# A change to a kernel

A Trainium2 kernel in raw Bass. Each change is traced through the code before it is run; then its result is given, and at the end why.

## The inputs

From the reference program:

~~~python
kernel_name = 'mk_macaron_d1_jaxref_r8_279c5a'
~~~

The reference program's inputs, by name, type and shape:

~~~text
L0_attn_x: float32 [4, 512, 128]
L0_attn_sink_bias: float32 []
L0_attn_Wq: float32 [128, 128]
L0_attn_bq: float32 [128]
L0_attn_Wk: float32 [32, 128]
L0_attn_bk: float32 [32]
L0_attn_Wv: float32 [32, 128]
L0_attn_bv: float32 [32]
L0_attn_Wo: float32 [128, 128]
L0_attn_bo: float32 [128]
L0_ffn_gate_w: float32 [8, 128]
L0_ffn_W1: float32 [8, 128, 512]
L0_ffn_b1: float32 [8, 512]
L0_ffn_W2: float32 [8, 512, 128]
L0_ffn_b2: float32 [8, 128]
L0_ffn_sW1: float32 [128, 512]
L0_ffn_sb1: float32 [512]
L0_ffn_sW2: float32 [512, 128]
L0_ffn_sb2: float32 [128]
~~~

## The kernel

This version passes the check below. Parts that the changes do not touch are left out, as marked.

~~~python
from collections import namedtuple
from contextlib import ExitStack
import concourse.bass as bass
from concourse import mybir
ALU = mybir.AluOpType
ACT = mybir.ActivationFunctionType
AX = mybir.AxisListType
F32 = mybir.dt.float32
F16 = mybir.dt.float16
BF16 = mybir.dt.bfloat16
P = 128
WS = 64.0
EPS = 1e-5
MASKED = -1e30
def macaron_kernel(nc, x_in, sink_in, wq_in, bq_in, wk_in, bk_in, wv_in, bv_in, wo_in, bo_in,
                   gate_in, w1_in, b1_in, w2_in, b2_in, sw1_in, sb1_in, sw2_in, sb2_in, out):
    NBLK, BT, D = x_in.shape
    E, _, F = w1_in.shape
    NE = E + 1
    TT = BT // P
    FC = F // P
    CH = NE * FC
    NU = 2 * NBLK
    KVD = wk_in.shape[0]
    HD = 16
    G = KVD // HD
    HG = D // HD // G
    WIN = 32
    STRIPS = BT // WIN
    HS = STRIPS // 2
    KW = 2 * WIN
    VC = HD + 2
    ZB, HB = 3, 3
    H32 = 4
    assert D == P and CH % ZB == 0 and NE % HB == 0 and CH % H32 == 0
    with ExitStack() as ctx:
        def sb(name, shape, dt=F32):
            return ctx.enter_context(nc.sbuf_tensor(name, shape, dt))
        def sem(name):
            return ctx.enter_context(nc.semaphore(name))
        z = ctx.enter_context(nc.psum_tensor("z", [P, ZB, BT], F32))
        y = ctx.enter_context(nc.psum_tensor("y", [P, 2, BT], F32))
        m = ctx.enter_context(nc.psum_tensor("m", [P, 3, BT], F32))
        x = sb("x", [P, NU, TT, D])
        w1_raw, w2_raw = sb("w1_raw", [P, NE, F]), sb("w2_raw", [P, NE, F])
        w1_hi, w1_lo = sb("w1_hi", [P, NE, FC, P], F16), sb("w1_lo", [P, NE, FC, P], F16)
        w2_hi, w2_lo = sb("w2_hi", [P, NE, FC, D], F16), sb("w2_lo", [P, NE, FC, D], F16)
        b1 = sb("b1", [P, NE, FC])
        xt_hi, xt_lo = sb("xt_hi", [P, NU, BT], F16), sb("xt_lo", [P, NU, BT], F16)
        h32 = sb("h32", [P, H32, BT])
        h_hi, h_lo = sb("h_hi", [P, HB, FC, BT], F16), sb("h_lo", [P, HB, FC, BT], F16)
        ident, ident16, identb = sb("ident", [P, P]), sb("ident16", [P, P], F16), sb("identb", [P, P], BF16)
        gate_raw = sb("gate_raw", [E, D])
        gate_hi, gate_lo = sb("gate_hi", [P, E], F16), sb("gate_lo", [P, E], F16)
        lg, dd, th, sel = (sb(n, [P, TT, E]) for n in ("lg", "dd", "th", "sel"))
        pair, cmp, before = sb("pair", [P, TT, E, E]), sb("cmp", [P, TT, E, E]), sb("before", [P, E, E])
        rank, sl, top = sb("rank", [P, TT, E]), sb("sl", [P, TT, E]), sb("top", [P, TT])
        s_next, s_cur = sb("s_next", [P, TT, E]), sb("s_cur", [P, TT, E])
        c3 = sb("c3", [P, TT, 96], F16)
        c3t = sb("c3t", [96, BT], F16)
        b2_raw, b2_hi = sb("b2_raw", [96, D]), sb("b2_hi", [96, D], F16)
        b2_st = sb("b2_st", [96, D], F16)
        wq_raw, wk_raw, wo_raw = sb("wq_raw", [P, D]), sb("wk_raw", [P, D]), sb("wo_raw", [P, D])
        wo_perm, wv_raw = sb("wo_perm", [P, D]), sb("wv_raw", [KVD, D])
        AW = 3 * P + KVD
# ... lines 66 to 71 left out
        xres = sb("xres", [P, TT, D])
        q32, k32 = sb("q32", [P, BT]), sb("k32", [P, BT])
        q_hi, q_lo = sb("q_hi", [P, BT], F16), sb("q_lo", [P, BT], F16)
        k_hi, k_lo = sb("k_hi", [P, WIN + BT], F16), sb("k_lo", [P, WIN + BT], F16)
# ... lines 76 to 79 left out
        NS = G * HS
        mx, mxs = sb("mx", [P, NS]), sb("mxs", [P, NS])
        pe_ = sb("p_exp", [P, NS * KW + NS])
        pt_hi, pt_lo = sb("pt_hi", [P, G, HS // 2, P], F16), sb("pt_lo", [P, G, HS // 2, P], F16)
        den, rden = sb("den", [P, 2, HS // 2, G]), sb("rden", [P, 2, HS // 2, G])
        o32 = sb("o32", [P, HS, G, HD])
# ... lines 86 to 88 left out
        Norm = namedtuple("Norm", "stats mv ve rstd xn s_stats s_aggr s_var s_rstd s_xn s_t s_hi s_xt")
        def norm(n):
            return Norm(sb(n + "_stats", [P, TT, 6]), sb(n + "_mv", [P, TT, 2]), sb(n + "_ve", [P, TT]),
                        sb(n + "_rstd", [P, TT]), sb(n + "_xn", [P, TT, D]),
# ... lines 93 to 121 left out
        v_done, v32_done, v_hi_done, v_ready = sem("v_done"), sem("v32_done"), sem("v_hi_done"), sem("v_ready")
# ... lines 123 to 128 left out
        def slot(buf, u):
            if isinstance(u, int):
                return buf[:, u]
            view = buf[:, bass.ds(u, 1)]
            return view.rearrange("p a t d -> p (a t) d") if len(view.shape) == 4 else view.rearrange("p a t -> p (a t)")
        def wait(eng, s, value):
            if not isinstance(value, int) or value > 0:
                eng.wait_ge(s, value)
        def y_bank(e):
            return y[:, e % 2] if e < NE - 1 else m[:, 0]
        def strided(ap, offset, dims):
            return bass.AP(ap.tensor, offset, dims)
        STEPS = 9
        block = ctx.enter_context(nc.Block())
        @block.sync
        def _(sp):
            def load_x(b):
                sp.dma_start(x[:, b], x_in[b].rearrange("(t p) d -> p t d", p=P)).then_inc(x_loaded[b], 16)
            def load_w1(e):
                src = sw1_in if e == 0 else w1_in[e - 1]
                sp.dma_start(w1_raw[:, e], src).then_inc(w1_loaded[e], 16)
            def load_w2(e):
                src = sw2_in if e == 0 else w2_in[e - 1]
                sp.dma_start(w2_raw[:, e], src.rearrange("(p c) h -> p (c h)", c=FC)).then_inc(w2_loaded[e], 16)
            load_x(0)
            load_w1(0)
            sp.dma_start(b1[:, 0], sb1_in.rearrange("(p c) -> p c", c=FC)).then_inc(b1_loaded, 16)
            sp.dma_start(b1[:, 1:NE], b1_in.rearrange("e (p c) -> p e c", c=FC)).then_inc(b1_loaded, 16)
            load_w2(0)
            for e in range(1, NE):
# ... lines 159 to 237 left out
        def _(pe):
            def first_product(u, e, c):
                n = 4 * e + c
                if c == 0 and e == 0:
                    pe.wait_ge(pre.s_xt, u + 1)
                if c == 0 and isinstance(u, int) and u == 0:
                    pe.wait_ge(w1_split, e + 1)
                wait(pe, gelu_done, u * CH + n + 1 - ZB)
                bank = z[:, n % ZB, :]
                pe.matmul(bank, w1_hi[:, e, c, :], slot(xt_hi, u), start=True, stop=False)
                pe.matmul(bank, w1_hi[:, e, c, :], slot(xt_lo, u), start=False, stop=False)
                pe.matmul(bank, w1_lo[:, e, c, :], slot(xt_hi, u), start=False, stop=True).then_inc(z_ready, 1)
            def second_product(u, e, c):
                if c == 0:
                    if isinstance(u, int) and u == 0:
                        pe.wait_ge(w2_split, e + 1)
                    wait(pe, y_used, u * NE + e - (2 if e < 2 else 1))
                pe.wait_ge(h_ready, u * CH + 4 * e + c + 1)
                for t in range(TT):
                    cols = slice(t * P, (t + 1) * P)
                    hi, lo, to = h_hi[:, e % HB, c, cols], h_lo[:, e % HB, c, cols], y_bank(e)[:, cols]
                    pe.matmul(to, hi, w2_hi[:, e, c, :], start=(c == 0 and t == 0), stop=False, skip_group_check=True)
                    pe.matmul(to, hi, w2_lo[:, e, c, :], start=False, stop=False, skip_group_check=True)
                    last = pe.matmul(to, lo, w2_hi[:, e, c, :], start=False, stop=(c == FC - 1), skip_group_check=True)
                if e == 0 and c == FC - 1:
                    if isinstance(u, int) and u == 0:
                        pe.wait_ge(b2_ready, 1)
                    pe.wait_ge(c_used, u + 1)
                    for t in range(TT):
                        cols = slice(t * P, (t + 1) * P)
                        last = pe.matmul(y_bank(e)[:, cols], c3t[:, cols], b2_st[:, :], start=False, stop=True,
                                         skip_group_check=True)
                if c == FC - 1:
                    last.then_inc(y_ready, 1)
            def turn(n, count, bank):
                pe.wait_ge(n.s_xn, count)
                for t in range(TT):
                    last = pe.transpose(m[:, bank, t * P:(t + 1) * P], n.xn[:, t, :], ident[:, :])
                last.then_inc(n.s_t, 1)
            def three(to, a_hi, a_lo, b_hi, b_lo, start=True, stop=True):
                pe.matmul(to, a_hi, b_hi, start=start, stop=False, skip_group_check=True)
                pe.matmul(to, a_hi, b_lo, start=False, stop=False, skip_group_check=True)
                return pe.matmul(to, a_lo, b_hi, start=False, stop=stop, skip_group_check=True)
            def logits(v):
                pe.wait_ge(pre.s_xt, v + 1)
                if isinstance(v, int) and v == 0:
                    pe.wait_ge(gate_ready, 1)
                for t in range(TT):
                    cols = slice(t * P, (t + 1) * P)
                    last = three(m[:, 2, t * E:(t + 1) * E], slot(xt_hi, v)[:, cols], slot(xt_lo, v)[:, cols],
                                 gate_hi[:, :], gate_lo[:, :], start=(t == 0))
                last.then_inc(lg_ready, 1)
            def turn_c(v):
                pe.wait_ge(c_ready, v + 1)
                for t in range(TT):
                    last = pe.transpose(m[0:96, 2, t * 64:(t + 1) * 64].bitcast(F16), c3[:, t, :], ident16[:, :])
                last.then_inc(c_turned, 1)
            def turn_weights():
                pe.wait_ge(aw_loaded, 16 * (2 * G * HG + 7))
                pe.transpose(m[:, 0, 0:P], wq_raw[:, :], ident[:, :])
                pe.transpose(m[:, 0, P:2 * P], wk_raw[:, :], ident[:, :])
                pe.wait_ge(wo_ready, 1)
                pe.transpose(m[:, 0, 2 * P:3 * P], wo_perm[:, :], ident[:, :])
                pe.transpose(m[:, 0, 3 * P:AW], wv_raw[:, :], ident[0:KVD, 0:KVD]).then_inc(aw_turned, 1)
            def queries_keys(u):
                pe.wait_ge(att.s_xt, u)
                if isinstance(u, int) is False:
                    pe.wait_ge(aw_ready, 1)
                xh, xl = xa_hi[:, WIN:], xa_lo[:, WIN:]
                three(m[:, 0, :], aw_hi[:, 0:P], aw_lo[:, 0:P], xh, xl)
                three(m[:, 1, :], aw_hi[:, P:2 * P], aw_lo[:, P:2 * P], xh, xl).then_inc(qk_done, 1)
            def values(u):
                for j in range(HS):
                    for par in range(2):
                        at = slice(j * KW + par * WIN, j * KW + par * WIN + KW)
                        last = three(m[par * KW:(par + 1) * KW, 2, j * KVD:(j + 1) * KVD], xa_hi[:, at], xa_lo[:, at],
                                     aw_hi[:, 3 * P:AW], aw_lo[:, 3 * P:AW], start=(j == 0))
                last.then_inc(v_done, 1)
            def scores(u, hf):
                if hf == 0:
                    pe.wait_ge(q_ready, u)
                else:
                    pe.wait_ge(o_done, 2 * u - 1)
                for g in range(G):
                    pe.matmul(m[:, g, :], identb[:, :], win[:, hf:hf + HS, :].rearrange("p s k -> p (s k)"),
                              start=True, stop=False, skip_group_check=True)
                for i in range(HS):
                    s = hf * HS + i
                    for g in range(G):
                        r = slice(g * HG * HD, (g + 1) * HG * HD)
                        last = three(m[:, g, i * KW:(i + 1) * KW],
                                     qm_hi[r, s, :, :].rearrange("p h q -> p (h q)"),
                                     qm_lo[r, s, :, :].rearrange("p h q -> p (h q)"),
                                     k_hi[r, s * WIN:s * WIN + KW], k_lo[r, s * WIN:s * WIN + KW], start=False)
                last.then_inc(s_ready, 1)
            def turn_probs(u, hf):
                pe.wait_ge(exp_done, 2 * u - 1 + hf)
                for g in range(G):
                    for j in range(HS // 2):
                        at = g * HS * KW + j * 2 * KW
                        last = pe.transpose(m[:, g, j * P:(j + 1) * P], pe_[:, at:at + 2 * KW], ident[:, :])
                last.then_inc(p_turned, 1)
            def outputs(u, hf):
                pe.wait_ge(pt_ready, 2 * u - 1 + hf)
                if hf == 0:
                    pe.wait_ge(v_ready, u)
                for j in range(HS // 2):
                    for g in range(G):
                        for par in range(2):
                            r = slice(par * KW, (par + 1) * KW)
                            at = (j * G + g) * VC
                            jj = hf * (HS // 2) + j
                            last = three(m[:, par, at:at + VC], pt_hi[r, g, j, :], pt_lo[r, g, j, :],
                                         v_hi[r, jj, g, :], v_lo[r, jj, g, :], start=(j == 0 and g == 0))
                last.then_inc(pv_done, 1)
            def project(u):
                pe.wait_ge(ot_ready, 2 * u)
                for t in range(TT):
                    cols = slice(t * P, (t + 1) * P)
                    last = three(m[:, 1, cols], ot_hi[:, cols], ot_lo[:, cols],
                                 aw_hi[:, 2 * P:3 * P], aw_lo[:, 2 * P:3 * P], start=(t == 0))
                last.then_inc(out_ready, 1)
            def unit(u, first=False, attend=False, last=False):
                for s in range(NE):
                    for q in range(FC):
                        first_product(u, s, q)
                        if s > 0:
                            second_product(u, s - 1, q)
                        elif not first:
                            second_product(u - 1, NE - 1, q)
                        if attend:
                            if (s, q) == (2, 0):
                                turn(att, u, 1)
                            if (s, q) == (2, 2):
                                queries_keys(u)
                            if (s, q) == (2, 3):
                                values(u)
                            if (s, q) == (3, 2):
                                scores(u, 0)
                            if (s, q) == (4, 2):
                                turn_probs(u, 0)
                            if (s, q) == (5, 1):
                                outputs(u, 0)
                            if (s, q) == (5, 3):
                                scores(u, 1)
                            if (s, q) == (6, 3):
                                turn_probs(u, 1)
                            if (s, q) == (7, 2):
                                outputs(u, 1)
                            if (s, q) == (8, 1):
                                project(u)
                        if not last:
                            if (s, q) == (3, 3):
                                turn(pre, u + 2, 2)
                            if (s, q) == (4, 3):
                                logits(u + 1)
                            if (s, q) == (8, 0):
                                turn_c(u + 1)
                        if first:
                            if (s, q) == (0, 0):
                                logits(0)
                            if (s, q) == (1, 1):
                                turn_c(0)
                            if (s, q) == (7, 0):
                                turn_weights()
            pe.wait_ge(made, 3)
            pe.wait_ge(gate_loaded, 16)
            pe.transpose(m[:, 1, 0:E], gate_raw[:, :], ident[0:E, 0:E]).then_inc(gate_turned, 1)
            turn(pre, 1, 2)
            unit(0, first=True)
            with pe.Fori(1, NBLK + 1) as u:
                unit(u, attend=True)
            with pe.Fori(NBLK + 1, NU - 1) as u:
                unit(u)
            unit(NU - 1, last=True)
            for q in range(FC):
                second_product(NU - 1, NE - 1, q)
        @block.scalar
        def _(act):
            def gelu(u, e, c):
                n = 4 * e + c
                act.wait_ge(z_ready, u * CH + n + 1)
                wait(act, h_ready, u * CH + n + 1 - H32)
                bank, bias = z[:, n % ZB, :], b1[:, e, c:c + 1]
                op = act.activation(h32[:, n % H32, :], bank, ACT.Gelu, bias=bias, scale=1 / WS)
                if c < FC - 1:
                    op = act.activation(h_hi[:, e % HB, c, :], bank, ACT.Gelu, bias=bias, scale=1 / WS)
                op.then_inc(gelu_done, 1)
            def split_w1(e):
                act.wait_ge(w1_loaded[e], 16)
                act.activation(w1_hi[:, e], w1_raw[:, e].rearrange("h (p c) -> h c p", c=FC), ACT.Copy, scale=WS)\
                    .then_inc(w1_hi_done, 1)
            def split_w2(e):
                act.wait_ge(w2_loaded[e], 16)
                act.activation(w2_hi[:, e].rearrange("p c h -> p (c h)"), w2_raw[:, e], ACT.Copy, scale=WS)\
                    .then_inc(w2_hi_done, 1)
            def normed_hi(n, count, to, bank):
                act.wait_ge(n.s_t, count)
                act.activation(to, m[:, bank, :], ACT.Copy).then_inc(n.s_hi, 1)
            def tanh(v):
                act.wait_ge(gate_step, v * STEPS + STEPS - 1)
                act.activation(th[:, :, :], dd[:, :, :], ACT.Tanh).then_inc(th_ready, 1)
            def keep_c(v):
                act.wait_ge(c_turned, v + 1)
                act.activation(c3t[:, :], m[0:96, 2, 0:BT // 2].bitcast(F16), ACT.Copy).then_inc(c_used, 1)
            def unit(u, first=False, attend=False, last=False):
                for s in range(NE):
                    for q in range(FC):
                        gelu(u, s, q)
                        if attend:
                            if (s, q) == (2, 1):
                                normed_hi(att, u, xa_hi[:, WIN:], 1)
                            if (s, q) == (2, 3):
                                act.wait_ge(qk_done, u)
                                act.activation(q32[:, :], m[:, 0, :], ACT.Identity, bias=bq4[:, :], scale=0.25 / WS)
                                act.activation(k32[:, :], m[:, 1, :], ACT.Identity, bias=bk[:, :], scale=1 / WS)\
                                    .then_inc(q32_ready, 1)
                            for hf, at in enumerate([(4, 1), (6, 2)]):
                                if (s, q) == at:
                                    act.wait_ge(p_ready, 2 * u - 1 + hf)
                                    act.activation(pe_[:, :], pe_[:, :], ACT.Exp).then_inc(exp_done, 1)
                            for hf, at in enumerate([(4, 3), (7, 0)]):
                                if (s, q) == at:
                                    act.wait_ge(p_turned, 2 * u - 1 + hf)
                                    act.activation(pt_hi[:, :, :, :].rearrange("p g j k -> p g (j k)"), m[:, 0:2, :],
                                                   ACT.Copy).then_inc(pt_hi_done, 1)
                        if not last:
                            if (s, q) == (4, 0):
                                normed_hi(pre, u + 2, slot(xt_hi, u + 1), 2)
                            if (s, q) == (7, 1):
                                tanh(u + 1)
                            if (s, q) == (8, 1):
                                keep_c(u + 1)
                        if first:
                            if (s, q) == (0, 0):
                                split_w2(0)
                            if (s, q) == (0, 3):
                                tanh(0)
                            if (s, q) == (1, 2):
                                keep_c(0)
                            if q == 1 and s < NE - 1:
                                split_w1(s + 1)
                            if q == 3 and s < NE - 1:
                                split_w2(s + 1)
                            if (s, q) == (7, 1):
                                act.wait_ge(aw_turned, 1)
                                act.activation(aw_hi[:, :], m[:, 0, 0:AW], ACT.Copy, scale=WS).then_inc(aw_hi_done, 1)
                                act.activation(bq4[:, :], bq[:, :], ACT.Copy, scale=0.25).then_inc(aw_hi_done, 1)
            split_w1(0)
            act.wait_ge(gate_turned, 1)
            act.activation(gate_hi[:, :], m[:, 1, 0:E], ACT.Copy, scale=WS).then_inc(gate_hi_done, 1)
            normed_hi(pre, 1, slot(xt_hi, 0), 2)
            act.wait_ge(b1_loaded, 32)
            unit(0, first=True)
            act.wait_ge(aw_hi_done, 2)
            with act.Fori(1, NBLK + 1) as u:
                unit(u, attend=True)
            with act.Fori(NBLK + 1, NU - 1) as u:
                unit(u)
            unit(NU - 1, last=True)
        @block.vector
        def _(dve):
            def statistics(n, count, tokens):
                for t in range(TT):
                    op = dve.bn_stats(n.stats[:, t, :], tokens[:, t, :])
                op.then_inc(n.s_stats, 1)
            def variances(n, count):
                for t in range(TT):
                    op = dve.bn_aggr(n.mv[:, t, :], n.stats[:, t, :])
                op.then_inc(n.s_aggr, 1)
                dve.wait_ge(n.s_aggr, count)
                dve.tensor_scalar(n.ve[:, :], n.mv[:, :, 1], EPS, None, ALU.add).then_inc(n.s_var, 1)
            def normalize(n, count, tokens):
                dve.wait_ge(n.s_rstd, count)
                for t in range(TT):
                    op = dve.tensor_scalar(n.xn[:, t, :], tokens[:, t, :], n.mv[:, t, 0:1], n.rstd[:, t:t + 1],
                                           ALU.subtract, ALU.mult)
                op.then_inc(n.s_xn, 1)
            def normed_lo(n, count, to, hi, bank):
                dve.wait_ge(n.s_hi, count)
                dve.tensor_tensor(to, m[:, bank, :], hi, ALU.subtract).then_inc(n.s_xt, 1)
            def hidden(u, e, c):
                n = 4 * e + c
                dve.wait_ge(gelu_done, u * CH + n + 1)
                hi, src = h_hi[:, e % HB, c, :], h32[:, n % H32, :]
                if c == FC - 1:
                    dve.tensor_copy(hi, src).then_inc(h_hi_done, 1)
                    dve.wait_ge(h_hi_done, u * NE + e + 1)
                dve.tensor_tensor(h_lo[:, e % HB, c, :], src, hi, ALU.subtract).then_inc(h_ready, 1)
            def combine(u, e, final=False):
# ... lines 528 to 532 left out
                for t in range(TT):
                    scale = 0.5 / WS if e == 0 else s_cur[:, t, e - 1:e]
                    op = dve.scalar_tensor_tensor(tokens[:, t, :], y_bank(e)[:, t * P:(t + 1) * P], scale,
                                                  tokens[:, t, :], ALU.mult, ALU.add)
                    if final:
                        op.then_inc(last_tile, 1)
                if not final:
                    op.then_inc(y_used, 1)
            def router(v, step):
                if step > 0:
                    dve.wait_ge(gate_step, v * STEPS + step)
                if step == 0:
                    dve.wait_ge(lg_ready, v + 1)
                    op = dve.tensor_scalar(lg[:, :, :], m[:, 2, 0:TT * E].rearrange("p (t e) -> p t e", e=E),
                                           1 / WS, None, ALU.mult)
                if step == 1:
                    op = dve.tensor_tensor(pair[:, :, :, :], lg[:, :, :].unsqueeze(2).broadcast_to([P, TT, E, E]),
                                           lg[:, :, :].unsqueeze(3).broadcast_to([P, TT, E, E]), ALU.subtract)
                if step == 2:
                    op = dve.tensor_tensor(cmp[:, :, :, :], pair[:, :, :, :],
                                           before[:, :, :].unsqueeze(1).broadcast_to([P, TT, E, E]), ALU.is_ge)
                if step == 3:
                    op = dve.tensor_reduce(rank[:, :, :], cmp[:, :, :, :], AX.X, ALU.add)
                if step == 4:
                    op = dve.tensor_scalar(sel[:, :, :], rank[:, :, :], 1.5, 0.25 / WS, ALU.is_lt, ALU.mult)
                if step == 5:
                    op = dve.tensor_tensor(sl[:, :, :], sel[:, :, :], lg[:, :, :], ALU.mult)
                if step == 6:
                    op = dve.tensor_reduce(top[:, :], sl[:, :, :], AX.X, ALU.add)
                if step == 7:
                    op = dve.scalar_tensor_tensor(dd[:, :, :], top[:, :].unsqueeze(2).broadcast_to([P, TT, E]),
                                                  -2.0 * WS, lg[:, :, :], ALU.mult, ALU.add)
                if step == 8:
                    dve.wait_ge(th_ready, v + 1)
                    op = dve.scalar_tensor_tensor(s_next[:, :, :], th[:, :, :], 1.0, sel[:, :, :], ALU.add, ALU.mult)
                op.then_inc(gate_step, 1)
            def weights_c(v):
                dve.wait_ge(gate_step, v * STEPS + STEPS)
                dve.tensor_scalar(c3[:, :, 0:E], s_next[:, :, :], 2.0 * WS, None, ALU.mult).then_inc(c_step, 1)
                dve.wait_ge(c_step, v + 1)
                dve.scalar_tensor_tensor(c3[:, :, 32:32 + E], s_next[:, :, :], 2.0 * WS, c3[:, :, 0:E],
                                         ALU.mult, ALU.subtract)
                dve.tensor_copy(c3[:, :, 64:64 + E], c3[:, :, 0:E]).then_inc(c_ready, 1)
            def split_w1(e):
                dve.wait_ge(w1_hi_done, e + 1)
                dve.scalar_tensor_tensor(w1_lo[:, e], w1_raw[:, e].rearrange("h (p c) -> h c p", c=FC), WS,
                                         w1_hi[:, e], ALU.mult, ALU.subtract).then_inc(w1_split, 1)
            def split_w2(e):
                dve.wait_ge(w2_hi_done, e + 1)
                dve.scalar_tensor_tensor(w2_lo[:, e].rearrange("p c h -> p (c h)"), w2_raw[:, e], WS,
                                         w2_hi[:, e].rearrange("p c h -> p (c h)"), ALU.mult, ALU.subtract)\
                    .then_inc(w2_split, 1)
            def split_b2():
                dve.wait_ge(b2_loaded, 6 * 16)
                dve.tensor_scalar(b2_hi[:, :], b2_raw[:, :], WS, None, ALU.mult).then_inc(b2_step, 1)
                dve.wait_ge(b2_step, 1)
                dve.tensor_copy(b2_st[0:64, :], b2_hi[0:64, :])
                dve.scalar_tensor_tensor(b2_st[64:96, :], b2_raw[64:96, :], WS, b2_hi[64:96, :],
                                         ALU.mult, ALU.subtract).then_inc(b2_ready, 1)
            def split_qk(u):
                dve.wait_ge(q32_ready, u)
                dve.tensor_copy(q_hi[:, :], q32[:, :])
                dve.tensor_copy(k_hi[:, WIN:], k32[:, :]).then_inc(q_hi_done, 1)
                dve.wait_ge(q_hi_done, u)
                dve.tensor_tensor(q_lo[:, :], q32[:, :], q_hi[:, :], ALU.subtract)
                dve.tensor_tensor(k_lo[:, WIN:], k32[:, :], k_hi[:, WIN:], ALU.subtract).then_inc(q_split, 1)
            def mask_heads(u):
                dve.wait_ge(q_split, u)
                for src, to in ((q_hi, qm_hi), (q_lo, qm_lo)):
                    for h in range(HG):
                        op = dve.tensor_scalar(to[:, :, h, :], src[:, :].rearrange("p (s q) -> p s q", q=WIN),
                                               head[:, h:h + 1], None, ALU.mult)
                op.then_inc(q_ready, 1)
            def keep_values(u):
                dve.wait_ge(v_done, u)
                dve.scalar_tensor_tensor(v32[:, :, :], m[:, 2, 0:HS * KVD].rearrange("p (j c) -> p j c", c=KVD), 1 / WS,
                                         bv[:, :].unsqueeze(1).broadcast_to([P, HS, KVD]), ALU.mult, ALU.add)\
                    .then_inc(v32_done, 1)
                dve.wait_ge(v32_done, u)
                src = v32[:, :, :].rearrange("p j (g d) -> p j g d", d=HD)
                dve.tensor_copy(v_hi[:, :, :, 0:HD], src).then_inc(v_hi_done, 1)
                dve.wait_ge(v_hi_done, u)
                dve.tensor_tensor(v_lo[:, :, :, 0:HD], src, v_hi[:, :, :, 0:HD], ALU.subtract).then_inc(v_ready, 1)
            def softmax_max(u, hf):
                dve.wait_ge(s_ready, 2 * u - 1 + hf)
                dve.tensor_reduce(mx[:, :], m[:, 0:2, :].rearrange("p g (s k) -> p (g s) k", k=KW), AX.X, ALU.max)\
                    .then_inc(mx_done, 1)
                dve.wait_ge(mx_done, 2 * u - 1 + hf)
                dve.tensor_scalar(mxs[:, :], mx[:, :], sink[:, 0:1], None, ALU.max).then_inc(mxs_done, 1)
            def softmax_less_max(u, hf):
                dve.wait_ge(mxs_done, 2 * u - 1 + hf)
                dve.tensor_tensor(pe_[:, 0:NS * KW].rearrange("p (s k) -> p s k", k=KW),
                                  m[:, 0:2, :].rearrange("p g (s k) -> p (g s) k", k=KW),
                                  mxs[:, :].unsqueeze(2).broadcast_to([P, NS, KW]), ALU.subtract)
                dve.tensor_scalar(pe_[:, NS * KW:], mxs[:, :], -1.0, sink[:, 0:1], ALU.mult, ALU.add)\
                    .then_inc(p_ready, 1)
            def probs_lo(u, hf):
                dve.wait_ge(pt_hi_done, 2 * u - 1 + hf)
                dve.tensor_tensor(pt_lo[:, :, :, :].rearrange("p g j k -> p g (j k)"), m[:, 0:2, :],
                                  pt_hi[:, :, :, :].rearrange("p g j k -> p g (j k)"), ALU.subtract)\
                    .then_inc(pt_ready, 1)
            def outputs_norm(u, hf):
                n = 2 * u - 1 + hf
                pv = m[:, 0:2, 0:HS // 2 * G * VC].rearrange("p a (j g c) -> p a j g c", g=G, c=VC)
                dve.wait_ge(pv_done, n)
                dve.tensor_tensor(den[:, :, :, :], pv[:, :, :, :, HD],
                                  pe_[:, NS * KW:].rearrange("p (g j a) -> p a j g", a=2, g=G), ALU.add)\
                    .then_inc(den_done, 1)
                dve.wait_ge(den_done, n)
                dve.reciprocal(rden[:, :, :, :], den[:, :, :, :]).then_inc(rden_done, 1)
                dve.wait_ge(rden_done, n)
                for par in range(2):
                    op = dve.tensor_tensor(o32[:, par::2, :, :], pv[:, par, :, :, 0:HD],
                                           rden[:, par].unsqueeze(3).broadcast_to([P, HS // 2, G, HD]), ALU.mult)
                op.then_inc(o_done, 1)
            def outputs_turn(u, hf):
                n = 2 * u - 1 + hf
                cols = slice(hf * HS * WIN, (hf + 1) * HS * WIN)
                dve.wait_ge(o_done, n)
                dve.transpose(ot32[:, :], o32[:, :, :, :].rearrange("p s g d -> p (s g d)")).then_inc(ot_turned, 1)
                dve.wait_ge(ot_turned, n)
                dve.tensor_copy(ot_hi[:, cols], ot32[:, :]).then_inc(ot_hi_done, 1)
                dve.wait_ge(ot_hi_done, n)
                dve.tensor_tensor(ot_lo[:, cols], ot32[:, :], ot_hi[:, cols], ALU.subtract).then_inc(ot_ready, 1)
            def unit(u, first=False, attend=False, last=False):
                for s in range(NE):
                    for q in range(FC):
                        if attend and (s, q) == (1, 2):
                            dve.wait_ge(att.s_stats, u)
                        if not last and (s, q) == (3, 2):
                            dve.wait_ge(pre.s_stats, u + 2)
                        hidden(u, s, q)
                        if attend and (s, q) == (1, 2):
                            variances(att, u)
                        if not last and (s, q) == (3, 2):
                            variances(pre, u + 2)
                        if q == 0:
                            if s >= 2:
                                combine(u, s - 2)
                            elif not first:
                                combine(u - 1, NE - 2 + s)
                        if (s, q) == (1, 1):
                            wait(dve, y_used, u * NE)
                            dve.wait_ge(gate_step, (u + 1) * STEPS)
                            dve.tensor_copy(s_cur[:, :, :], s_next[:, :, :]).then_inc(s_cur_ready, 1)
                        if attend:
                            if (s, q) == (1, 1):
                                dve.wait_ge(y_used, u * NE)
                                dve.tensor_tensor(xres[:, :, :], slot(x, u - 1),
                                                  bo[:, :].unsqueeze(1).broadcast_to([P, TT, D]), ALU.add)
                                statistics(att, u, slot(x, u - 1))
                            if (s, q) == (1, 3):
                                normalize(att, u, slot(x, u - 1))
                            if (s, q) == (2, 1):
                                normed_lo(att, u, xa_lo[:, WIN:], xa_hi[:, WIN:], 1)
                            if (s, q) == (3, 0):
                                split_qk(u)
                            if (s, q) == (3, 1):
                                mask_heads(u)
                            if (s, q) == (3, 2):
                                keep_values(u)
                            for hf, at in enumerate([(3, 3), (6, 0)]):
                                if (s, q) == at:
                                    softmax_max(u, hf)
                            for hf, at in enumerate([(4, 0), (6, 1)]):
                                if (s, q) == at:
                                    softmax_less_max(u, hf)
                            for hf, at in enumerate([(4, 3), (7, 0)]):
                                if (s, q) == at:
                                    probs_lo(u, hf)
                            for hf, at in enumerate([(5, 2), (7, 3)]):
                                if (s, q) == at:
                                    outputs_norm(u, hf)
                            for hf, at in enumerate([(5, 3), (8, 0)]):
                                if (s, q) == at:
                                    outputs_turn(u, hf)
                            if (s, q) == (8, 2):
                                dve.wait_ge(out_ready, u)
                                dve.scalar_tensor_tensor(slot(x, u + NBLK - 1), m[:, 1, :].rearrange("p (t d) -> p t d", d=D),
                                                         1 / WS, xres[:, :, :], ALU.mult, ALU.add).then_inc(x_attended, 1)
                        if not last:
                            if (s, q) == (3, 1):
                                if first:
                                    dve.wait_ge(x_loaded[1], 16)
                                elif attend:
                                    for b in range(2, NBLK):
                                        dve.wait_ge(x_loaded[b], 16)
                                statistics(pre, u + 2, slot(x, u + 1))
                            if (s, q) == (3, 3):
                                normalize(pre, u + 2, slot(x, u + 1))
                            if (s, q) == (4, 1):
                                normed_lo(pre, u + 2, slot(xt_lo, u + 1), slot(xt_hi, u + 1), 2)
                            for step, at in enumerate([(5, 0), (5, 1), (5, 2), (5, 3), (6, 0), (6, 1), (6, 2), (6, 3), (7, 1)]):
                                if (s, q) == at:
                                    router(u + 1, step)
                            if (s, q) == (7, 2):
                                weights_c(u + 1)
                        if first:
                            if (s, q) == (0, 0):
                                split_w2(0)
                                for step in range(0, 3):
                                    router(0, step)
                            if (s, q) == (0, 1):
                                for step in range(3, 8):
                                    router(0, step)
                            if (s, q) == (0, 3):
                                router(0, 8)
                                weights_c(0)
                            if q == 1 and s < NE - 1:
                                split_w1(s + 1)
                            if q == 3 and s < NE - 1:
                                split_w2(s + 1)
                            if (s, q) == (1, 2):
                                split_b2()
                            if (s, q) == (6, 0):
                                dve.wait_ge(aw_loaded, 16 * (2 * G * HG + 7))
                                dve.tensor_copy(wo_perm[:, :].rearrange("p (h g d) -> p h g d", h=HG, g=G),
                                                wo_raw[:, :].rearrange("p (g h d) -> p h g d", h=HG, g=G))\
                                    .then_inc(wo_ready, 1)
                            if (s, q) == (7, 1):
                                dve.wait_ge(aw_hi_done, 1)
                                dve.scalar_tensor_tensor(aw_lo[:, :], m[:, 0, 0:AW], WS, aw_hi[:, :], ALU.mult,
                                                         ALU.subtract).then_inc(aw_ready, 1)
            dve.memset(b2_raw[:, :], 0.0).then_inc(b2_zero, 1)
            dve.memset(c3[:, :, :], 0.0).then_inc(dve_made, 1)
            dve.wait_ge(dve_made, 1)
            dve.memset(c3[:, :, E:E + 1], 1.0)
            dve.memset(c3[:, :, 64 + E:65 + E], 1.0)
            dve.memset(xa_hi[:, 0:WIN], 0.0)
            dve.memset(xa_lo[:, 0:WIN], 0.0)
            dve.memset(k_hi[:, 0:WIN], 0.0)
            dve.memset(k_lo[:, 0:WIN], 0.0)
# ... lines 765 to 783 left out
            with dve.Fori(1, NBLK + 1) as u:
                unit(u, attend=True)
            with dve.Fori(NBLK + 1, NU - 1) as u:
                unit(u)
            unit(NU - 1, last=True)
            combine(NU - 1, NE - 2)
            combine(NU - 1, NE - 1, final=True)
_INS = ["L0_attn_x", "L0_attn_sink_bias", "L0_attn_Wq", "L0_attn_bq", "L0_attn_Wk", "L0_attn_bk", "L0_attn_Wv",
        "L0_attn_bv", "L0_attn_Wo", "L0_attn_bo", "L0_ffn_gate_w", "L0_ffn_W1", "L0_ffn_b1", "L0_ffn_W2",
        "L0_ffn_b2", "L0_ffn_sW1", "L0_ffn_sb1", "L0_ffn_sW2", "L0_ffn_sb2"]
_OUTS = [((4, 512, 128), "float32")]
def kernel(**inputs):
# ... lines 796 to 801 left out
    for name in _INS:
        a = _np.ascontiguousarray(inputs[name])
        arrays[f"in_{name}_dram"] = a
        args.append(nc.dram_tensor(f"in_{name}_dram", a.shape, _mybir.dt.from_np(a.dtype), kind="ExternalInput").ap())
    for i, (shape, dtype) in enumerate(_OUTS):
        dt = _mybir.dt.from_np(_np.dtype(dtype))
        args.append(nc.dram_tensor(f"out_{i}_dram", shape, dt, kind="ExternalOutput").ap())
# ... lines 809 to 812 left out
~~~

## The check

Each version is built for the chip and then run in the instruction-level simulator with its race detector on. The run must end, and the outputs must be finite and agree with the reference within bounds. A version can fail by a data race, a semaphore race, a deadlock, NaN or inf, wrong values, a read of memory that it has not written, or a refusal by the build. The simulator fills memory that was never written with NaN and refuses most reads of bytes that still belong to an earlier tile.

## Change 1, to the kernel above

~~~diff
--- before.py
+++ after.py
@@ -12,6 +12,13 @@
 WS = 64.0
 EPS = 1e-5
 MASKED = -1e30
+PE_AT = dict(turn_att=10, qk=12, v=13, scores=(17, 24), turn_p=(20, 27), pv=(22, 29), project=33,
+             turn_pre=16, logits=19, turn_c=32, logits0=0, turn_c0=5, turn_w=28)
+ACT_AT = dict(hi_att=10, q32=12, exp=(18, 25), pt_hi=(20, 27),
+              hi_pre=16, tanh=29, c3t=32, tanh0=3, c3t0=6, w_hi=29)
+DVE_AT = dict(stats_att=5, var_att=6, xn_att=7, lo_att=10, split_qk=13, mask=14, v=15, max=(16, 24), less=(17, 25),
+              pt_lo=(20, 27), norm=(22, 29), turn_o=(23, 30), add=33,
+              stats_pre=9, var_pre=11, xn_pre=12, lo_pre=17, router=20, c=30, b2=6, wo=24, w_lo=29)
 def macaron_kernel(nc, x_in, sink_in, wq_in, bq_in, wk_in, bk_in, wv_in, bv_in, wo_in, bo_in,
                    gate_in, w1_in, b1_in, w2_in, b2_in, sw1_in, sb1_in, sw2_in, sb2_in, out):
     NBLK, BT, D = x_in.shape
@@ -360,45 +367,43 @@
             def unit(u, first=False, attend=False, last=False):
                 for s in range(NE):
                     for q in range(FC):
+                        i = FC * s + q
                         first_product(u, s, q)
                         if s > 0:
                             second_product(u, s - 1, q)
                         elif not first:
                             second_product(u - 1, NE - 1, q)
                         if attend:
-                            if (s, q) == (2, 0):
+                            if i == PE_AT["turn_att"]:
                                 turn(att, u, 1)
-                            if (s, q) == (2, 2):
+                            if i == PE_AT["qk"]:
                                 queries_keys(u)
-                            if (s, q) == (2, 3):
+                            if i == PE_AT["v"]:
                                 values(u)
-                            if (s, q) == (3, 2):
-                                scores(u, 0)
-                            if (s, q) == (4, 2):
-                                turn_probs(u, 0)
-                            if (s, q) == (5, 1):
-                                outputs(u, 0)
-                            if (s, q) == (5, 3):
-                                scores(u, 1)
-                            if (s, q) == (6, 3):
-                                turn_probs(u, 1)
-                            if (s, q) == (7, 2):
-                                outputs(u, 1)
-                            if (s, q) == (8, 1):
+                            for hf in range(2):
+                                if i == PE_AT["scores"][hf]:
+                                    scores(u, hf)
+                                if i == PE_AT["turn_p"][hf]:
+                                    turn_probs(u, hf)
+                                if i == PE_AT["pv"][hf]:
+                                    outputs(u, hf)
+                            if i == PE_AT["project"]:
                                 project(u)
                         if not last:
-                            if (s, q) == (3, 3):
+                            if i == PE_AT["turn_pre"]:
+                                if attend:
+                                    pe.wait_ge(v32_done, u)
                                 turn(pre, u + 2, 2)
-                            if (s, q) == (4, 3):
+                            if i == PE_AT["logits"]:
                                 logits(u + 1)
-                            if (s, q) == (8, 0):
+                            if i == PE_AT["turn_c"]:
                                 turn_c(u + 1)
                         if first:
-                            if (s, q) == (0, 0):
+                            if i == PE_AT["logits0"]:
                                 logits(0)
-                            if (s, q) == (1, 1):
+                            if i == PE_AT["turn_c0"]:
                                 turn_c(0)
-                            if (s, q) == (7, 0):
+                            if i == PE_AT["turn_w"]:
                                 turn_weights()
             pe.wait_ge(made, 3)
             pe.wait_ge(gate_loaded, 16)
@@ -443,43 +448,43 @@
             def unit(u, first=False, attend=False, last=False):
                 for s in range(NE):
                     for q in range(FC):
+                        i = FC * s + q
                         gelu(u, s, q)
                         if attend:
-                            if (s, q) == (2, 1):
+                            if i == ACT_AT["hi_att"]:
                                 normed_hi(att, u, xa_hi[:, WIN:], 1)
-                            if (s, q) == (2, 3):
+                            if i == ACT_AT["q32"]:
                                 act.wait_ge(qk_done, u)
                                 act.activation(q32[:, :], m[:, 0, :], ACT.Identity, bias=bq4[:, :], scale=0.25 / WS)
                                 act.activation(k32[:, :], m[:, 1, :], ACT.Identity, bias=bk[:, :], scale=1 / WS)\
                                     .then_inc(q32_ready, 1)
-                            for hf, at in enumerate([(4, 1), (6, 2)]):
-                                if (s, q) == at:
+                            for hf in range(2):
+                                if i == ACT_AT["exp"][hf]:
                                     act.wait_ge(p_ready, 2 * u - 1 + hf)
                                     act.activation(pe_[:, :], pe_[:, :], ACT.Exp).then_inc(exp_done, 1)
-                            for hf, at in enumerate([(4, 3), (7, 0)]):
-                                if (s, q) == at:
+                                if i == ACT_AT["pt_hi"][hf]:
                                     act.wait_ge(p_turned, 2 * u - 1 + hf)
                                     act.activation(pt_hi[:, :, :, :].rearrange("p g j k -> p g (j k)"), m[:, 0:2, :],
                                                    ACT.Copy).then_inc(pt_hi_done, 1)
                         if not last:
-                            if (s, q) == (4, 0):
+                            if i == ACT_AT["hi_pre"]:
                                 normed_hi(pre, u + 2, slot(xt_hi, u + 1), 2)
-                            if (s, q) == (7, 1):
+                            if i == ACT_AT["tanh"]:
                                 tanh(u + 1)
-                            if (s, q) == (8, 1):
+                            if i == ACT_AT["c3t"]:
                                 keep_c(u + 1)
                         if first:
-                            if (s, q) == (0, 0):
+                            if i == 0:
                                 split_w2(0)
-                            if (s, q) == (0, 3):
+                            if i == ACT_AT["tanh0"]:
                                 tanh(0)
-                            if (s, q) == (1, 2):
+                            if i == ACT_AT["c3t0"]:
                                 keep_c(0)
                             if q == 1 and s < NE - 1:
                                 split_w1(s + 1)
                             if q == 3 and s < NE - 1:
                                 split_w2(s + 1)
-                            if (s, q) == (7, 1):
+                            if i == ACT_AT["w_hi"]:
                                 act.wait_ge(aw_turned, 1)
                                 act.activation(aw_hi[:, :], m[:, 0, 0:AW], ACT.Copy, scale=WS).then_inc(aw_hi_done, 1)
                                 act.activation(bq4[:, :], bq[:, :], ACT.Copy, scale=0.25).then_inc(aw_hi_done, 1)
@@ -657,14 +662,15 @@
             def unit(u, first=False, attend=False, last=False):
                 for s in range(NE):
                     for q in range(FC):
-                        if attend and (s, q) == (1, 2):
+                        i = FC * s + q
+                        if attend and i == DVE_AT["var_att"]:
                             dve.wait_ge(att.s_stats, u)
-                        if not last and (s, q) == (3, 2):
+                        if not last and i == DVE_AT["var_pre"]:
                             dve.wait_ge(pre.s_stats, u + 2)
                         hidden(u, s, q)
-                        if attend and (s, q) == (1, 2):
+                        if attend and i == DVE_AT["var_att"]:
                             variances(att, u)
-                        if not last and (s, q) == (3, 2):
+                        if not last and i == DVE_AT["var_pre"]:
                             variances(pre, u + 2)
                         if q == 0:
                             if s >= 2:
@@ -676,56 +682,52 @@
                             dve.wait_ge(gate_step, (u + 1) * STEPS)
                             dve.tensor_copy(s_cur[:, :, :], s_next[:, :, :]).then_inc(s_cur_ready, 1)
                         if attend:
-                            if (s, q) == (1, 1):
+                            if i == DVE_AT["stats_att"]:
                                 dve.wait_ge(y_used, u * NE)
                                 dve.tensor_tensor(xres[:, :, :], slot(x, u - 1),
                                                   bo[:, :].unsqueeze(1).broadcast_to([P, TT, D]), ALU.add)
                                 statistics(att, u, slot(x, u - 1))
-                            if (s, q) == (1, 3):
+                            if i == DVE_AT["xn_att"]:
                                 normalize(att, u, slot(x, u - 1))
-                            if (s, q) == (2, 1):
+                            if i == DVE_AT["lo_att"]:
                                 normed_lo(att, u, xa_lo[:, WIN:], xa_hi[:, WIN:], 1)
-                            if (s, q) == (3, 0):
+                            if i == DVE_AT["split_qk"]:
                                 split_qk(u)
-                            if (s, q) == (3, 1):
+                            if i == DVE_AT["mask"]:
                                 mask_heads(u)
-                            if (s, q) == (3, 2):
+                            if i == DVE_AT["v"]:
                                 keep_values(u)
-                            for hf, at in enumerate([(3, 3), (6, 0)]):
-                                if (s, q) == at:
+                            for hf in range(2):
+                                if i == DVE_AT["max"][hf]:
                                     softmax_max(u, hf)
-                            for hf, at in enumerate([(4, 0), (6, 1)]):
-                                if (s, q) == at:
+                                if i == DVE_AT["less"][hf]:
                                     softmax_less_max(u, hf)
-                            for hf, at in enumerate([(4, 3), (7, 0)]):
-                                if (s, q) == at:
+                                if i == DVE_AT["pt_lo"][hf]:
                                     probs_lo(u, hf)
-                            for hf, at in enumerate([(5, 2), (7, 3)]):
-                                if (s, q) == at:
+                                if i == DVE_AT["norm"][hf]:
                                     outputs_norm(u, hf)
-                            for hf, at in enumerate([(5, 3), (8, 0)]):
-                                if (s, q) == at:
+                                if i == DVE_AT["turn_o"][hf]:
                                     outputs_turn(u, hf)
-                            if (s, q) == (8, 2):
+                            if i == DVE_AT["add"]:
                                 dve.wait_ge(out_ready, u)
                                 dve.scalar_tensor_tensor(slot(x, u + NBLK - 1), m[:, 1, :].rearrange("p (t d) -> p t d", d=D),
                                                          1 / WS, xres[:, :, :], ALU.mult, ALU.add).then_inc(x_attended, 1)
                         if not last:
-                            if (s, q) == (3, 1):
+                            if i == DVE_AT["stats_pre"]:
                                 if first:
                                     dve.wait_ge(x_loaded[1], 16)
                                 elif attend:
                                     for b in range(2, NBLK):
                                         dve.wait_ge(x_loaded[b], 16)
                                 statistics(pre, u + 2, slot(x, u + 1))
-                            if (s, q) == (3, 3):
+                            if i == DVE_AT["xn_pre"]:
                                 normalize(pre, u + 2, slot(x, u + 1))
-                            if (s, q) == (4, 1):
+                            if i == DVE_AT["lo_pre"]:
                                 normed_lo(pre, u + 2, slot(xt_lo, u + 1), slot(xt_hi, u + 1), 2)
-                            for step, at in enumerate([(5, 0), (5, 1), (5, 2), (5, 3), (6, 0), (6, 1), (6, 2), (6, 3), (7, 1)]):
-                                if (s, q) == at:
+                            for step in range(STEPS):
+                                if i == DVE_AT["router"] + step + (step == STEPS - 1):
                                     router(u + 1, step)
-                            if (s, q) == (7, 2):
+                            if i == DVE_AT["c"]:
                                 weights_c(u + 1)
                         if first:
                             if (s, q) == (0, 0):
@@ -742,14 +744,14 @@
                                 split_w1(s + 1)
                             if q == 3 and s < NE - 1:
                                 split_w2(s + 1)
-                            if (s, q) == (1, 2):
+                            if i == DVE_AT["b2"]:
                                 split_b2()
-                            if (s, q) == (6, 0):
+                            if i == DVE_AT["wo"]:
                                 dve.wait_ge(aw_loaded, 16 * (2 * G * HG + 7))
                                 dve.tensor_copy(wo_perm[:, :].rearrange("p (h g d) -> p h g d", h=HG, g=G),
                                                 wo_raw[:, :].rearrange("p (g h d) -> p h g d", h=HG, g=G))\
                                     .then_inc(wo_ready, 1)
-                            if (s, q) == (7, 1):
+                            if i == DVE_AT["w_lo"]:
                                 dve.wait_ge(aw_hi_done, 1)
                                 dve.scalar_tensor_tensor(aw_lo[:, :], m[:, 0, 0:AW], WS, aw_hi[:, :], ALU.mult,
                                                          ALU.subtract).then_inc(aw_ready, 1)
~~~

### Trace

1. The diff, hunk by hunk.
 - Module level adds the dicts `PE_AT`, `ACT_AT` and `DVE_AT`, holding positions i = 4s+q.
 - PE `unit`: turn_att 8→10, qk 10→12, v 11→13, scores 14,23→17,24, turn_p 18,27→20,27, pv 21,30→22,29, turn_pre 15→16. project 33, logits 19, turn_c 32, logits0 0, turn_c0 5 and turn_w 28 are equal. A new `pe.wait_ge(v32_done, u)` precedes `turn(pre, ...)` in attended units. PSUM banks m0, m1, m2.
 - ACT `unit`: hi_att 9→10, q32 11→12, exp 17,26→18,25, pt_hi 19,28→20,27, c3t 33→32. The rest are equal.
 - DVE `unit`: lo_att 9→10, split_qk 12→13, mask 13→14, v 14→15, max 15,24→16,24, less 16,25→17,25, pt_lo 19,28→20,27, norm 22,31→22,29, turn_o 23,32→23,30, add 34→33, stats_pre 13→9, var_pre 14→11, xn_pre 15→12. lo_pre 17, router, c 30, b2 6, wo 24 and w_lo 29 are equal.

2. Rules for a deadlock, from the backbone. PE item i waits `gelu_done` for gelu i-3 and `h_ready` for hidden i-4. ACT gelu i waits `z_ready` of first_product i and `h_ready` of hidden i-4. DVE hidden i waits gelu i. Extras follow their item. So an extra at PE p may wait on ACT or DVE extras at ≤ p. An ACT extra at a may wait on PE ≤ a+3 and DVE ≤ a. A DVE extra at d may wait on PE ≤ d+4 and ACT ≤ d+4.

3. First half of attention against these rules. DVE xn_att 7 feeds PE 10. PE 10 feeds ACT 10, which feeds DVE lo_att 10, which feeds PE qk 12. ACT q32 12 feeds DVE 13, then mask 14, then PE scores 17 (`q_ready`). PE values 13 feeds DVE 15. All fit.

4. Does DVE max at 16 hang, since it waits `s_ready` from PE scores at 17? PE item 17 needs gelu 14, hidden 13, `q_ready` (DVE 14) and, through item 16, `v32_done` (DVE 15) and `pre.s_xn` (DVE 12). Its second_product(3,0) at item 16 needs `y_used` ≥ 9u+2, given by combine(u,1) at DVE item 12. None needs DVE past 15, so PE reaches 17.

5. Onward: less 17 → exp ACT 18 → turn_p PE 20 → pt_hi ACT 20 → pt_lo DVE 20 → pv PE 22 → norm DVE 22 → scores PE 24 (`o_done` ≥ 2u-1) → max DVE 24 → less DVE 25 → exp ACT 25. The last is the tight one: ACT waits DVE 25, whose hidden(25) wants gelu 25. ACT issues gelu(25) before the exp, so it holds. Then turn_p PE 27 → ACT 27 → DVE 27 → pv PE 29 → norm DVE 29 → turn_o DVE 30 → project PE 33 → add DVE 33. All within bounds.

6. Router side. Step indices are 20+step, with +1 for step 8: 20..27 and 29, the same as the old list. tanh ACT 29 needs step 7 at DVE 27. On DVE 29, norm waits PE 29 first and router 8 then waits `th_ready`; PE 29 needs gelu 26 and pt_lo 27, not router 8. c at 30 → turn_c PE 32 → keep_c ACT 32 fits.

7. Bank m2. In the old order, DVE keep_values (14) preceded normalize(pre) (15), so `pre.s_xn` covered the read of m2. Now xn_pre is at 12 and keep_values at 15: does PE turn at 16 overwrite m2 while the values are being read? The only op of keep_values that reads m2 is the one with `.then_inc(v32_done, 1)`, and PE waits `v32_done` ≥ u first. For u=1 this is 1, for u=4 it is 4, with one increment per attended unit. The increment is on the reading instruction itself, which the Trainium skill's PSUM page calls a completion signal. Closed. Unit 0 and units 5, 6 have no values, and the wait is guarded by `attend`.

8. Rest of m2. Turn at PE 16, ACT hi_pre, DVE lo_pre 17 through `s_hi`, then logits 19 waits `pre.s_xt` u+2. Router 0 reads after `lg_ready`. turn_c at 32 waits `c_ready`, which follows router steps. keep_c reads at ACT 32, and the next values at PE 13 come after `c_used` ≥ u+1 at second_product(u,0,3), item 7. In unit 0, turn_c0 at 5 and keep_c at ACT 6 are closed by `c_used` ≥ 1 at item 7, before turn at 16.

9. Banks m0 and m1. Turn_att writes m1 at 10 after `att.s_xn`, later in DVE order than the previous add (33). m0 holds y of e=8 in items 0..3, combined at DVE item 4; qk at 12 waits `att.s_xt` from DVE 10. Scores 17 waits `q_ready`, after `q32_ready`. turn_probs overwrites after `exp_done`, which follows `p_ready`, the last DVE read. Outputs wait `pt_ready`; scores 24 waits `o_done`. Project waits `ot_ready` 2u, after norm 29. Next unit's second_product(u,8,0) into m0 waits `y_used` for combine 6 at item 32, later than norm 29. Each hand-off has a completion wait.

10. SBUF reuse with the new distances. pt_hi at ACT 27 comes after `p_turned`, with PE having passed outputs 22 in order. pe_ is rewritten by DVE 25 after norm 22 and after turn_probs 20. o32 at 29 follows the transpose at 23, which is covered by `ot_turned`. c3t is rewritten after PE has read it at item 7. h_hi and h32 rings are tied to the backbone, which is unchanged.

11. Is x slot u+1 ready when stats_pre reads it at item 9? Unit 0 waits `x_loaded[1]`. Attended units wait `x_loaded[2]` and `[3]`. For u=3 the slot is 4, written by the add of unit 1; u=4 reads slot 5 from unit 2; u=6 reads slot 7 from unit 4. At least two units of DVE waits lie between. combine touches slots u and u-1 only, so no overlap.

12. Pre buffers. stats 9, `s_stats` wait before hidden(11), variances 11, normalize 12 waits `s_rstd`. pre.xn was last read by PE turn in the preceding unit, closed through `s_t` and `s_hi`. The sync lines that issue `x_loaded[1]` are also left out.

13. Names and legality. `i` is local in each `unit`; the inner `i` in scores is its own. No operand, dtype or shape changes, and no new memory. Every old branch has one key, and each fires once in 0..35, so semaphore totals are unchanged.

14. Weighing. No cycle, lost increment or unguarded bank reuse was found. The riskiest new access is the pre transpose into m2 after keep_values, closed by `pe.wait_ge(v32_done, u)`. The tightest waits, ACT exp at 25 on DVE 25 and DVE max at 16 on PE 17, both resolve. The remaining doubt is the unprinted inv_std and sync order. The forecast is a pass.

Verdict before the run: it passes the check (chance of passing: 90 in 100).

### Result

The version passed the check.

## Why change 1 passed

A near version failed with a data race:

~~~text
PsumBankConflict: PSUM bank conflict (core 0): DVE READ(m) and the earlier PE WRITE(m) both use PSUM bank 7, partitions 0-31, and nothing orders them: the earlier instruction is PE instruction #862 and engine DVE is only synchronized with PE instructions through #831.
Prior Instruction I-1320 :  PE Matmult out=[dt.float32@m_set+1408:[[1536, 128], [1, 128]]] in=[dt.float32@ident_set:[[128, 128], [1, 128]], dt.float32@pre_xn_set+384:[[512, 128], [1, 128]]] start_tensor_calc=True stop_tensor_calc=True is_transpose=True tile_size=(128, 128) tile_position=(0, 0)  update:S[pre_turned]++1
[cut]
~~~

From that version to this one:

~~~diff
--- before.py
+++ after.py
@@ -392,4 +392,6 @@
                         if not last:
                             if i == PE_AT["turn_pre"]:
+                                if attend:
+                                    pe.wait_ge(v32_done, u)
                                 turn(pre, u + 2, 2)
                             if i == PE_AT["logits"]:
~~~

The weak place is `m[:, 2]`. `values` writes it at item 13, `keep_values` reads it on DVE at item 15, and `turn(pre, u + 2, 2)` overwrites it from PE at item 16.

In the old kernel `keep_values` ran at item 14 and `normalize(pre, ...)` at 15, so the turn's wait on `n.s_xn` also covered the read. The change moves `xn_pre` to 12, ahead of `v` at 15, so `s_xn` no longer says anything about the read. The added `pe.wait_ge(v32_done, u)` restores the order: the sole `m` read in `keep_values` carries `.then_inc(v32_done, 1)`, once per attended unit.

The near version differs only by lacking that wait. Its message names the last transpose of `pre_xn_set`, with `update:S[pre_turned]++1`, writing bank 7. Counting z as banks 0-2 and y as 3-4, `m[:, 2]` is bank 7. The DVE read is not printed in full; it is likely that of `keep_values`, since DVE was synchronized only through PE #831 and `normed_lo` waits on `s_hi`, which follows the transposes.

The deciding rule comes from the message, that nothing orders the two, and from the PSUM page: accesses by two engines to one bank and quadrant need a semaphore.

On a chip. No chip run of this version is shown, and a pass in the simulator leaves that open.

The trace in hindsight. The forecast was right, and step 7 decided it: it found the lost cover of `s_xn` and closed it with `v32_done`, which the near run confirms.

Step 11, "At least two units of DVE waits lie between": from the add at item 33 of unit u-2 to the statistics at item 9 of unit u is 48 items, one whole unit of 36 plus 12.

Step 13, "Every old branch has one key": ACT's `(0, 0)` became `i == 0`, and several DVE branches keep `(s, q)`.

Step 14, "The tightest waits": DVE 16 on PE 17 has three items spare under step 2's own bound of PE 20; exp at 18 on DVE 17 has one.

Step 12 left `inv_std` and the sync lines open; the pass settles them for the simulator.

To carry over. When a schedule change moves a DVE producer ahead of a DVE read of a PSUM bank, check whether PE's wait on that producer had also been protecting the read, and find the wait that replaces it, on the reading instruction's own increment or on that of a later DVE compute instruction.
